# A change to a kernel

A Trainium2 kernel in raw Bass. Each change is traced through the code before it is run; then its result is given, and at the end why.

## The inputs

From the reference program:

~~~python
kernel_name = 'mk_conv_attn_hybrid_d2_conv_nchw128_r2_aab419'
~~~

The reference program's inputs, by name, type and shape:

~~~text
x: float32 [4, 64, 32, 32]
L0_conv_W_in_f: float32 [64, 256]
L0_conv_conv_w_f: float32 [128, 2]
L0_conv_conv_b_f: float32 [128]
L0_conv_W_x_f: float32 [128, 40]
L0_conv_W_dt_f: float32 [8, 128]
L0_conv_b_dt_f: float32 [128]
L0_conv_A_log_f: float32 [128, 16]
L0_conv_D_f: float32 [128]
L0_conv_W_out_f: float32 [128, 64]
L0_conv_W_in_b: float32 [64, 256]
L0_conv_conv_w_b: float32 [128, 2]
L0_conv_conv_b_b: float32 [128]
L0_conv_W_x_b: float32 [128, 40]
L0_conv_W_dt_b: float32 [8, 128]
L0_conv_b_dt_b: float32 [128]
L0_conv_A_log_b: float32 [128, 16]
L0_conv_D_b: float32 [128]
L0_conv_W_out_b: float32 [128, 64]
L0_conv_gn_gamma: float32 [64]
L0_conv_gn_beta: float32 [64]
L1_attn_Wq: float32 [64, 64]
L1_attn_Wk: float32 [64, 64]
L1_attn_Wv: float32 [64, 64]
L1_ffn_sigma: float32 [16]
L1_ffn_phi: float32 [2048, 16]
L1_ffn_M_u: float32 [4, 3, 64, 64]
L1_ffn_M_phi_plus: float32 [4, 16, 64, 64]
L1_ffn_M_phi_minus: float32 [4, 16, 64, 64]
L1_ffn_log_weights: float32 [4]
L1_ffn_gumbel: float32 [4]
~~~

## The kernel

This version passes the check below. Parts that the changes do not touch are left out, as marked.

~~~python
from contextlib import ExitStack
import concourse.bass as bass
from concourse import mybir
F32 = mybir.dt.float32
BF16 = mybir.dt.bfloat16
F32R = mybir.dt.float32r
ALU = mybir.AluOpType
ACT = mybir.ActivationFunctionType
AX = mybir.AxisListType
B = 4
C = 64
L = 1024
H = 512
D = 128
N = 16
R = 8
# ... lines 17 to 19 left out
DIRS = "fb"
DEEP = 4
PAIR = 4
DECAYS = 3
Y_LAG = 3
TILES = L // 128
SPANS = TILES // 2
SPAN = 2 * 128
EXPERTS = 4
# ... lines 29 to 36 left out
PARTS = 3
BC = 2 * N
DT_ROW = PARTS * BC
# ... lines 40 to 48 stand in the diff
        return
    engine.wait_ge(semaphore, count)
class Shared:
    pass
def attention_tensors(nc, ctx):
    def sb(name, shape, dt=F32):
        return ctx.enter_context(nc.sbuf_tensor(name, shape, dt))
    a = Shared()
    a.ident = sb("ident", [128, 128])
# ... lines 58 to 74 left out
def norm_tensors(nc, ctx):
    def sb(name, shape, dt=F32):
        return ctx.enter_context(nc.sbuf_tensor(name, shape, dt))
    g = Shared()
    g.cols = sb("gn_cols", [C, 2])
    g.both = sb("mixed_and_low", [128, L])
    g.mixed = g.both[0:C, :]
# ... lines 82 to 91 left out
def norm_squares(nc, act, g, b, junk, data):
    act.wait_ge(g.mixed_ready, b + 1)
    nc.scalar.activation(junk, data, ACT.Square, scale=GN_COUNT ** -0.5,
                         accum_out=g.sums[:, 1:2]).then_inc(g.squared_ready, 1)
# ... lines 96 to 115 left out
def norm_scale(nc, dve, g, b):
# ... lines 117 to 123 left out
    nc.vector.tensor_scalar(gn[:, 5:6], gn[:, 6:7], g.cols[:, 1:2], None, ALU.add).then_inc(g.ready, 1)
def norm_silu(nc, act, g, b):
    act.wait_ge(g.ready, b + 1)
    nc.scalar.activation(g.mixed[:, :], g.mixed[:, :], ACT.Silu, scale=g.gn[:, 4:5],
                         bias=g.gn[:, 5:6]).then_inc(g.act_ready, 1)
TOKEN_NORM = 5
def center_tokens(nc, dve, semaphore, count, v, cen, sq, small, lo=0, hi=TILES):
    v, cen, sq, small = v[:, lo:hi, :], cen[:, lo:hi, :], sq[:, lo:hi, :], small[:, :, lo:hi]
    def chain(step, instruction):
        instruction.then_inc(semaphore, 1)
        dve.wait_ge(semaphore, count + step)
# ... lines 135 to 139 left out
    nc.vector.tensor_scalar(small[:, 1, :], small[:, 1, :], 1.0 / C, LN_EPS, ALU.mult, ALU.add).then_inc(semaphore, 1)
def mamba_stage(nc, ins, a, g, e, x1):
    with ExitStack() as ctx:
        def sb(name, shape, dt=F32):
            return ctx.enter_context(nc.sbuf_tensor(name, shape, dt))
        def sem(name):
            return ctx.enter_context(nc.semaphore(name))
        x_pair = sb("x_pair", [2 * C, B, L + 1])
        x_flat = x_pair.rearrange("c b t -> c (b t)")
        packed_in = [sb(f"packed_in_{d}", [2 * C, 3, D]) for d in DIRS]
        w_in, taps, w_gate = ([p[:, j, :] for p in packed_in] for j in range(3))
        w_conv = [sb(f"w_conv_{d}", [2 * C, D]) for d in DIRS]
        packed_inner = [sb(f"packed_inner_{d}", [D, DT_ROW + R + C + N + 2]) for d in DIRS]
        w_x = [p[:, 0:DT_ROW + R] for p in packed_inner]
        w_out = [p[:, DT_ROW + R:DT_ROW + R + C] for p in packed_inner]
        a_log = [p[:, DT_ROW + R + C:DT_ROW + R + C + N] for p in packed_inner]
        cols = [p[:, DT_ROW + R + C + N:] for p in packed_inner]
# ... lines 157 to 163 stand in the diff
        bc_rows = nc.dram_tensor("bc_rows", (2, 2 * N, L), F32, kind="Internal").ap()
# ... lines 165 to 173 stand in the diff
        hidden = [sb(f"hidden_{i}", [D, L]) for i in range(DEEP)]
        b_wide = [sb(f"b_wide_{i}", [D, L]) for i in range(BC_DEEP)]
        c_wide = [sb(f"c_wide_{i}", [D, L]) for i in range(BC_DEEP)]
        drive = [sb(f"drive_{i}", [D, L]) for i in range(2)]
        prod = [sb(f"prod_{i}", [D, L]) for i in range(PAIR)]
        mixed = g.mixed
        xn_t = z_raw[0:C, :]
        cen, sq = (soft[:, j * H:(j + 1) * H].rearrange("p (i c) -> p i c", c=C) for j in range(2))
        xn = a.late[:, H:2 * H].rearrange("p (i c) -> p i c", c=C)
        ps_x = ctx.enter_context(nc.psum_tensor("ps_x", [128, L], F32))
        ps_d = ctx.enter_context(nc.psum_tensor("ps_d", [128, L], F32))
        ps_y = ctx.enter_context(nc.psum_tensor("ps_y", [128, L], F32))
        ps_w = ctx.enter_context(nc.psum_tensor("ps_w", [128, L], F32))
        names = """weights_in x_in z_taken consts w_conv_ready a_ready bc_out
# ... lines 188 to 200 stand in the diff
         ) = [sem(name) for name in names.split()]
        first_in = [sem(f"first_in_{d}") for d in DIRS]
        b_in = [sem(f"b_in_{i}") for i in range(BC_DEEP)]
        c_in = [sem(f"c_in_{i}") for i in range(BC_DEEP)]
        FIRST = 16 * 3, 16
        WEIGHTS = 16 * (2 * 3 + 1)
# ... lines 207 to 219 stand in the diff
            return own_states(last).index(s) % DECAYS
        def decay_freed(u, s, last=False):
            at = own_states(last).index(s) - DECAYS
            if at >= 0:
                return N * u + own_states(last)[at] + 1
            return N * (u - 1) + [p for p in own_states(False) if decay_slot(p) == at + DECAYS][-1] + 1
        def halves(t):
            return [t[:, h * H:(h + 1) * H] for h in range(L // H)]
        with nc.Block() as block:
            @block.sync
            def _(sp):
# ... lines 231 to 236 left out
                for i, d in enumerate(DIRS):
# ... lines 238 to 240 left out
                    sp.dma_start(w_dt[i][DT_ROW:DT_ROW + R, :], ins[f"W_dt_{d}"]).then_inc(weights_in, 16)
                    sp.dma_start(w_dt[i][DT_ROW + R:DT_ROW + R + 1, :], ins[f"b_dt_{d}"]).then_inc(weights_in, 16)
                sp.dma_start(g.cols[:, :], ins["gn_cols"]).then_inc(weights_in, 16)
# ... lines 244 to 254 left out
                def store_rows(u, i):
                    sp.wait_ge(dt_low_ready, u + 1)
                    at_least(sp, prod_ready, N * (u - 1))
                    sp.dma_start(bc_rows[i], dt_low[BC_ROW:BC_ROW + 2 * N, :]).then_inc(bc_out, 16)
                def drive_done(u, s):
                    if s in shared(u == 2 * B - 1):
# ... lines 261 to 279 stand in the diff
                        if s == 12 and u < 2 * B - 1:
                            store_rows(u + 1, 1 - i)
# ... lines 282 to 291 left out
            def _(pool):
                zeros = [x_pair[C:, :, 0:1], x_pair[0:C, :, L:], ident[:, :]]
                for i, part in enumerate(zeros):
                    nc.gpsimd.memset(part, 0.0).then_inc(consts, 1)
                    pool.wait_ge(consts, i + 1)
                nc.gpsimd.memset(dt_low[DT_ROW:, :], 1.0).then_inc(consts, 1)
# ... lines 298 to 303 left out
                for i, (part, value) in enumerate(((a.mask[:, :, :, :], 0.0), (a.mask_t[:, :, :, :], 0.0),
                                                   (e.quarter[:, :], 0.25))):
                    nc.gpsimd.memset(part, value).then_inc(a.zeros, 1)
# ... lines 307 to 320 left out
                nc.gpsimd.tensor_tensor(e.sigma4[:, :], e.sigma[:, :], e.quarter[:, :], ALU.pow).then_inc(e.softmax_ready, 1)
                def residual(b):
# ... lines 323 to 332 stand in the diff
                        for s in range(N):
                            n, k = u * N + s, i * N + s
                            pool.wait_ge(hidden_ready, n + 1)
                            pool.wait_ge(c_in[s % BC_DEEP], 16 * (u * (N // BC_DEEP) + s // BC_DEEP + 1))
                            at_least(pool, prod_summed, n - PAIR + 1)
# ... lines 338 to 346 stand in the diff
                                if i == 1 and s == 8:
                                    residual(b - 1)
# ... lines 349 to 351 left out
                            if i == 1 and last and s == 5:
                                pool.wait_ge(ln_step, TOKEN_NORM)
                                nc.gpsimd.tensor_tensor(a.small[:, 2, :], a.small[:, 1, :], a.minus_half[:, :],
# ... lines 355 to 361 stand in the diff
                batch(B - 1, last=True)
            @block.tensor
            def _(pe):
                def project(i, b, w, done, ps=ps_w):
                    for h, out in enumerate(halves(ps)):
                        mm = nc.tensor.matmul(out, w, x_flat[:, bass.ds(b * (L + 1) + i + h * H, H)], start=True, stop=True)
                    mm.then_inc(done, 1)
# ... lines 369 to 375 stand in the diff
                    scanned(u - 1, WIDE_SHARED[0])
                    project(i, b, w_conv[i][:, :], xp_ready)
# ... lines 378 to 384 stand in the diff
                    for h, out in enumerate(halves(ps_w)):
# ... lines 386 to 416 stand in the diff
                    for h, out in enumerate(halves(ps_y)):
                        for i in range(2):
                            mm = nc.tensor.matmul(out[0:C, :], w_out[i], halves(gated[i])[h],
                                                  start=(i == 0), stop=(i == 1))
                    mm.then_inc(out_ready, 1)
                def batch(b, first=False, last=False):
                    for i in range(2):
                        u = 2 * b + i
                        for s in range(N):
                            n, k = u * N + s, i * N + s
                            v, j, bv = u + 1, 1 - i, (b if i == 0 else b + 1)
                            ahead = not (last and i == 1)
# ... lines 429 to 441 stand in the diff
                                        pe.wait_ge(first_in[1], FIRST[1])
                                        pe.wait_ge(w_conv_ready, 2)
                                    if first and i == 1:
                                        pe.wait_ge(x_in, X_LOADS)
# ... lines 446 to 466 stand in the diff
                                                 x1[:, SPAN * delta + parity:SPAN * (delta + 1):2], ident[0:C, 0:C])
                    mm.then_inc(tok_psum, 1)
                def normed():
                    pe.wait_ge(xn_ready, 1)
                    pe.wait_ge(tok_ready, 1)
                    scanned(2 * B - 1, LAST_SHARE[-1])
                    for t in range(TILES):
                        mm = nc.tensor.transpose(ps_w[0:C, t * 128:(t + 1) * 128], xn[:, t, :], ident[:, :])
# ... lines 475 to 487 left out
                def values():
                    pe.wait_ge(k_ready, 1)
                    for t in range(TILES):
                        mm = nc.tensor.matmul(ps_w[:, t * C:(t + 1) * C], xn_t[:, t * 128:(t + 1) * 128], a.wv[:, :],
# ... lines 492 to 497 left out
                project(0, 0, w_conv[0][:, :], xp_ready)
                pe.wait_ge(weights_in, WEIGHTS)
# ... lines 500 to 508 stand in the diff
                batch(B - 1, last=True)
                for k in range(2 * N - Y_LAG, 2 * N):
                    sum_states(2 * N * (B - 1) + k, k)
# ... lines 512 to 514 left out
            def _(act):
                def take_z(u, i, first=False):
                    act.wait_ge(z_ready, u + 1)
                    if not first:
                        at_least(act, gate_ready, u)
# ... lines 520 to 528 stand in the diff
                    nc.scalar.activation(gate[i][:, :], z_raw[:, :], ACT.Silu).then_inc(gate_ready, 1)
                def norm_take(b):
                    act.wait_ge(out_ready, b + 1)
                    at_least(act, g.x1_ready, b)
                    at_least(act, g.rows_out, 16 * b)
                    nc.scalar.activation(mixed[:, :], ps_y[0:C, :], ACT.Copy, accum_out=g.sums[:, 0:1]).then_inc(g.mixed_ready, 1)
                def take_low(u, i):
# ... lines 536 to 538 left out
                    nc.scalar.activation(dt_low[BC_ROW:DT_ROW + R, :], ps_w[BC_ROW:DT_ROW + R, :],
                                         ACT.Copy).then_inc(dt_low_ready, 1)
                def softplus_exp(u, i, first=False, squared=0):
                    act.wait_ge(dt_psum_ready, u + 1)
                    at_least(act, g.squared_ready, squared)
# ... lines 544 to 550 stand in the diff
                    act.wait_ge(exp_ready, u + 2)
                    at_least(act, minus_one_ready, u - 1)
                    nc.scalar.activation(one_plus[:, :], soft[:, :], ACT.Identity, bias=1.0).then_inc(one_plus_ready, 1)
                    act.wait_ge(one_plus_ready, u + 1)
                    if not first:
                        act.wait_ge(gate_ready, u + 1)
                        nc.scalar.activation(z_raw[:, :], one_plus[:, :], ACT.Copy, bias=-1.0).then_inc(minus_one_ready, 1)
                    at_least(act, hidden_ready, N * (u - 1))
                    at_least(act, dtx_ready, u - 1)
                    nc.scalar.activation(dt[i][:, :], one_plus[:, :], ACT.Ln).then_inc(ln_ready, 1)
                def take_dt(u, i):
                    act.wait_ge(dt_summed, u)
                    nc.scalar.activation(dt[i][:, :], ps_w[:, :], ACT.Copy).then_inc(dt_ready, 1)
                def keep_dtx(u):
# ... lines 565 to 570 stand in the diff
                    nc.scalar.activation(decay[decay_slot(s, last)][:, :], dt[i][:, :], ACT.Exp,
                                         scale=a_neg[i][:, s:s + 1]).then_inc(decay_ready, 1)
                def shared_decay_of(u, i, s, taken, count):
                    act.wait_ge(taken, count)
                    nc.scalar.activation((ps_w if s in WIDE_SHARED else ps_d)[:, :], dt[i][:, :], ACT.Exp,
                                         scale=a_neg[i][:, s:s + 1]).then_inc(share_decay, 1)
                def batch(b, first=False, last=False):
                    for i in range(2):
                        u = 2 * b + i
                        v, j = u + 1, 1 - i
                        final = last and i == 1
                        for s in range(N):
# ... lines 583 to 596 stand in the diff
                                if s == 9:
                                    act.wait_ge(xnt_psum, 1)
                                    nc.scalar.activation(xn_t, ps_w[0:C, :], ACT.Copy).then_inc(xnt_ready, 1)
                                if s == 12:
                                    act.wait_ge(q_psum, 1)
                                    nc.scalar.activation(a.q_parts[:, :], ps_w[:, :], ACT.Copy,
                                                         scale=float(C) ** -0.5).then_inc(q_high_ready, 1)
                                if s == 15:
                                    act.wait_ge(k_psum, 1)
                                    nc.scalar.activation(a.k_high[:, :], ps_w[:, :], ACT.Copy).then_inc(k_high_ready, 1)
                                continue
                            if first and i == 0 and s == 1:
                                act.wait_ge(e.w_step, 2)
                                nc.scalar.activation(e.w[:, 2, :], e.w[:, 0, :], ACT.Exp,
                                                     bias=e.w[:, 1, 0:1]).then_inc(e.softmax_ready, 1)
                            if s == 2:
                                take_z(v, j, first=first and i == 0)
                                shared_decay_of(u, i, POOL_STATES[0], hidden_ready, u * N + POOL_STATES[0])
                                shared_decay_of(u, i, WIDE_SHARED[0], z_taken, v)
                            if s == 3:
                                if first and i == 0:
                                    act.wait_ge(z_kept, 1)
                                    nc.scalar.activation(gate[0][:, :], gate[0][:, :], ACT.Silu).then_inc(gate_ready, 1)
                                silu_gate(v, j)
                                if not first:
                                    if i == 0:
# ... lines 623 to 634 stand in the diff
                            if s == 10:
# ... lines 636 to 639 left out
                            if s == N - 1:
# ... lines 641 to 646 stand in the diff
                nc.scalar.preload_act_table_set("natural_log_exp_and_others")
                take_low(0, 0)
                act.wait_ge(a_log_ready, 2)
# ... lines 650 to 655 left out
                nc.scalar.activation(gate[0][:, :], ps_y[:, :], ACT.Copy).then_inc(z_kept, 1)
# ... lines 657 to 659 left out
                act.wait_ge(drive_ready, 1)
                keep_dtx(0)
# ... lines 662 to 667 stand in the diff
                batch(B - 1, last=True)
                norm_take(B - 1)
            @block.vector
            def _(dve):
                def first_dt():
                    dve.wait_ge(exp_ready, 2)
                    nc.vector.scalar_tensor_tensor(out=z_raw[:, :], in0=ps_w[:, :], scalar=0.0, in1=soft[:, :],
                                                   op0=ALU.max, op1=ALU.add).then_inc(sum_step, 1)
                    dve.wait_ge(one_plus_ready, 1)
                    dve.wait_ge(sum_step, 1)
                    nc.vector.scalar_tensor_tensor(out=z_raw[:, :], in0=one_plus[:, :], scalar=-1.0, in1=z_raw[:, :],
                                                   op0=ALU.add, op1=ALU.subtract).then_inc(sum_step, 1)
                    dve.wait_ge(ln_ready, 1)
# ... lines 681 to 702 stand in the diff
                    order = slice(None) if i == 0 else slice(None, None, -1)
                    if s in shared(final):
                        dve.wait_ge(share_decay, shared_before(u, s, final) + 1)
# ... lines 706 to 713 stand in the diff
                def center_x():
                    dve.wait_ge(tok_ready, 1)
                    center_tokens(nc, dve, ln_step, 0, a.tok, cen, sq, a.small)
                def norm_x():
                    dve.wait_ge(ln_rstd, 1)
                    nc.vector.tensor_tensor(xn, cen, a.small[:, 2, :].unsqueeze(2).to_broadcast([128, TILES, C]),
                                            ALU.mult).then_inc(xn_ready, 1)
                def split_q():
                    dve.wait_ge(q_high_ready, 1)
                    nc.vector.scalar_tensor_tensor(out=a.q_parts[C:, :], in0=ps_w[C:, :], scalar=float(C) ** -0.5,
# ... lines 724 to 732 left out
                def take_values():
                    dve.wait_ge(v_psum, 1)
                    nc.vector.tensor_copy(a.v_one[:, :, 0:C], ps_w[:, 0:H].rearrange("p (i c) -> p i c", i=TILES)
                                          ).then_inc(v_ready, 1)
                first_attention = {4: center_x, 6: norm_x, 13: split_q}
                def batch(b, first=False, last=False):
                    for i in range(2):
                        u = 2 * b + i
                        final = last and i == 1
                        if not (first and i == 0):
                            dve.wait_ge(dtx_kept, u + 1)
# ... lines 744 to 753 stand in the diff
                            if s == N - 2 and not final:
# ... lines 755 to 765 left out
                nc.vector.tensor_tensor(w_conv[0][:, :], w_in[0], taps[0], ALU.mult).then_inc(w_conv_ready, 1)
                dve.wait_ge(consts, CONSTS)
                dve.wait_ge(weights_in, WEIGHTS)
                for i in range(2):
                    nc.vector.tensor_scalar(a_log[i], a_log[i], A_LOG_MAX, None, ALU.min).then_inc(a_log_ready, 1)
                dve.wait_ge(first_in[1], FIRST[1])
                nc.vector.tensor_tensor(w_conv[1][:, :], w_in[1], taps[1], ALU.mult).then_inc(w_conv_ready, 1)
                dve.wait_ge(exp_ready, 1)
# ... lines 774 to 781 stand in the diff
                    batch(b)
# ... lines 783 to 787 left out
def attention_stage(nc, ins, a, g, e, x1, x2, u_all, u_high, u_low):
    with ExitStack() as ctx:
        def sb(name, shape, dt=F32):
            return ctx.enter_context(nc.sbuf_tensor(name, shape, dt))
        def sem(name):
            return ctx.enter_context(nc.semaphore(name))
        ident, small = a.ident, a.small
# ... lines 795 to 840 left out
        def halves(t):
            return [t[:, h * H:(h + 1) * H] for h in range(L // H)]
        with nc.Block() as block:
# ... lines 844 to 884 left out
            def _(pe):
# ... lines 886 to 894 left out
                def normed(b):
                    pe.wait_ge(xn_ready, b)
                    at_least(pe, k_ready, b - 1)
                    for i in range(TILES):
                        h, at = divmod(i * 128, H)
# ... lines 900 to 919 left out
                def scores(b, lo, hi):
# ... lines 921 to 923 left out
                    for c in range(lo, hi):
                        i, at, n = pieces[c]
# ... lines 926 to 972 left out
                def turn_back(b, d, rows, back):
                    half, at = divmod(SPAN * d, H)
# ... lines 975 to 981 left out
                def slot(b):
                    ahead, after = b + 1 < B, b + 2 < B
# ... lines 984 to 1049 left out
            def _(act):
# ... lines 1051 to 1105 left out
                def slot(b):
                    ahead, after = b + 1 < B, b + 2 < B
# ... lines 1108 to 1158 left out
            def _(dve):
# ... lines 1160 to 1210 left out
                def reduce(b, lo, hi):
                    for c in range(lo, hi):
                        i, at, n = pieces[c]
# ... lines 1214 to 1234 left out
                def output(b, d):
# ... lines 1236 to 1239 left out
                    for j in range(2):
                        last = nc.vector.scalar_tensor_tensor(out=x2[:, 2 * d + j, b, :], in0=got[:, j, 0:C],
# ... lines 1242 to 1244 left out
                def slot(b):
                    ahead, after = b + 1 < B, b + 2 < B
# ... lines 1247 to 1308 left out
def weight_tensors(nc, ctx):
    def sb(name, shape, dt=F32):
        return ctx.enter_context(nc.sbuf_tensor(name, shape, dt))
# ... lines 1312 to 1326 left out
def expert_tensors(nc, ctx, e):
    def sb(name, shape, dt=F32):
        return ctx.enter_context(nc.sbuf_tensor(name, shape, dt))
# ... lines 1330 to 1352 left out
        for half in (0, C):
# ... lines 1354 to 1358 left out
    for slot in range(2):
# ... lines 1360 to 1375 left out
def expert_weights(nc, dve, e):
# ... lines 1377 to 1388 left out
    at = 8 + EXPERTS - 1
# ... lines 1390 to 1398 left out
        which, i = divmod(j, EXPERTS)
# ... lines 1400 to 1445 left out
HEAD = 128
# ... lines 1447 to 1451 left out
def turn_tokens(nc, att, u_all, q, banks):
    for i in range(TILES):
        bank, at = divmod(128 * (i // 2), 2 * HEAD)
        mm = nc.tensor.transpose(banks[bank].rearrange("p (a i) -> p a i", a=2)[:, i % 2, at:at + 128],
                                 u_all[:, i, 2 * q:2 * q + 2, :].rearrange("p b c -> p (b c)"), att.ident[:, :])
# ... lines 1457 to 1464 left out
def add_out(nc, dst, w_block, data, first=False):
    return nc.tensor.matmul(dst, w_block, data, start=first, stop=True, skip_group_check=True)
def taps_and_residual(nc, att, e, x2, u_t, q):
# ... lines 1468 to 1470 left out
        add_out(nc, dst, w_block, data, first=bank not in cleared)
        cleared.add(bank)
    for a in range(2):
        for tap in range(AR_TAPS):
            parity = (a + tap) % 2
            back = (tap + parity - a) // 2
            def held(lo, hi):
# ... lines 1478 to 1490 left out
def expert_stage(nc, ins, att, e, x2, u_all, u_high, u_low, out):
# ... lines 1492 to 1497 left out
    with ExitStack() as ctx:
        def sb(name, shape, dt=F32):
            return ctx.enter_context(nc.sbuf_tensor(name, shape, dt))
        def sem(name):
            return ctx.enter_context(nc.semaphore(name))
# ... lines 1503 to 1687 left out
def kernel(**inputs):
# ... lines 1689 to 1695 left out
    for d in DIRS:
        w_in, conv_w, w_x = given[f"W_in_{d}"], given[f"conv_w_{d}"], given[f"W_x_{d}"]
# ... lines 1698 to 1721 left out
~~~

## The check

Each version is built for the chip and then run in the instruction-level simulator with its race detector on. The run must end, and the outputs must be finite and agree with the reference within bounds. A version can fail by a data race, a semaphore race, a deadlock, NaN or inf, wrong values, a read of memory that it has not written, or a refusal by the build. The simulator fills memory that was never written with NaN and refuses most reads of bytes that still belong to an earlier tile.

## Change 1, to the kernel above

~~~diff
--- before.py
+++ after.py
@@ -40,9 +40,11 @@
 BC_ROW = DT_ROW - BC
 BC_DEEP = 4
 POOL_STATES = (2, 3, 6, 9, 15)
+TURNED_STATES = (4, 7, 10)
 WIDE_SHARED = POOL_STATES[1:4]
 DRIVE_OF = {2: 0, 3: 1, 6: 0, 9: 1, 15: 0}
 SHARE = len(POOL_STATES)
+TURNED = len(TURNED_STATES)
 SHARE_AHEAD = 3
 def at_least(engine, semaphore, count):
     if isinstance(count, int) and count <= 0:
@@ -157,7 +159,7 @@
         w_dt = [sb(f"w_dt_{d}", [128, D]) for d in DIRS]
         a_neg = [sb(f"a_neg_{d}", [D, N]) for d in DIRS]
         ident = a.ident
-        xc = [sb(f"xc_{d}", [D, L]) for d in DIRS]
+        xc = sb("xc", [D, L])
         gate = [sb(f"gate_{d}", [D, L]) for d in DIRS]
         dt = [sb(f"dt_{d}", [D, L]) for d in DIRS]
         dtx = sb("dtx", [D, L])
@@ -165,9 +167,10 @@
         gated = [sb(f"gated_{d}", [D, L]) for d in DIRS]
         z_raw = sb("z_raw", [D, L])
         soft = sb("soft", [D, L])
-        rectified = sb("rectified", [D, L])
+        dtx_t = sb("dtx_t", [128, TILES, D])
+        drive_t = sb("drive_t", [128, TILES, D])
+        b_t = sb("b_t", [128, TILES, N])
         minus_ident = sb("minus_ident", [128, 128])
-        skip = [sb(f"skip_{d}", [D, D]) for d in DIRS]
         one_plus = a.late[:, 0:L]
         dt_low = g.both
         decay = [sb(f"decay_{i}", [D, L]) for i in range(DECAYS)]
@@ -188,13 +191,15 @@
             decay_ready drive_ready hidden_ready prod_ready prod_summed xp_ready xc_ready
             z_ready gate_ready xdb_ready dt_low_ready
             dt_psum_ready abs_ready exp_ready ln_ready relu_ready dt_ready dtx_ready dtx_kept gated_ready
-            out_ready a_log_ready one_plus_ready minus_one_ready dt_summed share_ready share_decay diag_ready minus_ready z_kept sum_step tok_psum tok_ready ln_step ln_rstd xn_ready
+            out_ready a_log_ready one_plus_ready minus_one_ready dt_summed share_ready share_decay skip_ready minus_ready z_kept sum_step
+            dtx_turned dtx_t_ready drive_t_ready drive_turned tok_psum tok_ready ln_step ln_rstd xn_ready
             xnt_psum xnt_ready q_psum q_high_ready q_ready k_psum k_high_ready k_ready v_psum v_ready"""
         (weights_in, x_in, z_taken, consts, w_conv_ready, a_ready, bc_out,
          decay_ready, drive_ready, hidden_ready, prod_ready, prod_summed, xp_ready, xc_ready,
          z_ready, gate_ready, xdb_ready, dt_low_ready,
          dt_psum_ready, abs_ready, exp_ready, ln_ready, relu_ready, dt_ready, dtx_ready, dtx_kept,
-         gated_ready, out_ready, a_log_ready, one_plus_ready, minus_one_ready, dt_summed, share_ready, share_decay, diag_ready, minus_ready, z_kept, sum_step,
+         gated_ready, out_ready, a_log_ready, one_plus_ready, minus_one_ready, dt_summed, share_ready, share_decay, skip_ready, minus_ready, z_kept, sum_step,
+         dtx_turned, dtx_t_ready, drive_t_ready, drive_turned,
          tok_psum, tok_ready, ln_step,
          ln_rstd, xn_ready, xnt_psum, xnt_ready, q_psum, q_high_ready, q_ready, k_psum, k_high_ready,
          k_ready, v_psum, v_ready,
@@ -207,13 +212,30 @@
         X_LOADS = 16 * 2
         CONSTS = 7
         AHEAD = 2
-        LAST_SHARE = POOL_STATES[2:3]
+        LAST_SHARE = (2, 6)
+        LAST_TURNED = (7,)
         def shared(last):
             return LAST_SHARE if last else POOL_STATES
+        def turned(last):
+            return LAST_TURNED if last else TURNED_STATES
         def driven_before(u, s, last=False):
+            return (N - SHARE - TURNED) * u + s - sum(p < s for p in shared(last) + turned(last))
+        def decayed_before(u, s, last=False):
             return (N - SHARE) * u + s - sum(p < s for p in shared(last))
         def shared_before(u, s, last=False):
             return SHARE * u + sum(p < s for p in shared(last))
+        def turned_before(u, s, last=False):
+            return TURNED * u + sum(p < s for p in turned(last))
+        def spread_order(last):
+            return [(i, s) for i in range(2) for s in range(N) if s not in turned(last and i == 1)]
+        SLOT_ORDER = (0, 1, 2, 3) * 2 + (0, 1, 2) + (0, 1, 2, 3) * 3 + (0, 1, 2)
+        def b_slot(i, s, last):
+            at = spread_order(last).index((i, s))
+            return SLOT_ORDER[at] if at < len(SLOT_ORDER) else at - len(SLOT_ORDER)
+        def b_loads(b, i, s, last):
+            slot = b_slot(i, s, last)
+            rank = sum(b_slot(j, p, last) == slot for j, p in spread_order(last) if (j, p) < (i, s))
+            return 16 * (b * SLOT_ORDER.count(slot) + rank + 1)
         def own_states(last):
             return [s for s in range(N) if s not in shared(last)]
         def decay_slot(s, last=False):
@@ -261,19 +283,23 @@
                         sp.wait_ge(share_ready, shared_before(u, s, u == 2 * B - 1) + 1)
                     else:
                         sp.wait_ge(drive_ready, driven_before(u, s, u == 2 * B - 1) + 1)
+                held = {}
                 def spread(wide, row, done):
                     sp.dma_start(wide[:, :], bass.AP(bc_rows.tensor, row * L, [[0, 128], [1, L]])).then_inc(done, 16)
                 def spread_b(u, i, s):
-                    if u or s >= BC_DEEP:
-                        drive_done(*divmod(u * N + s - BC_DEEP, N))
-                    spread(b_wide[s % BC_DEEP], i * 2 * N + s, b_in[s % BC_DEEP])
+                    slot = b_slot(i, s, u // 2 == B - 1)
+                    if slot in held:
+                        drive_done(*held[slot])
+                    held[slot] = u, s
+                    spread(b_wide[slot], i * 2 * N + s, b_in[slot])
                 def spread_c(u, i, s):
                     at_least(sp, prod_ready, u * N + s - BC_DEEP + 1)
                     spread(c_wide[s % BC_DEEP], i * 2 * N + N + s, c_in[s % BC_DEEP])
                 def unit(u, i):
                     sp.wait_ge(bc_out, 16 * (u + 1))
                     for s in range(N):
-                        spread_b(u, i, s)
+                        if s not in turned(u == 2 * B - 1):
+                            spread_b(u, i, s)
                         if u or s:
                             before, state = divmod(u * N + s - 1, N)
                             spread_c(before, before % 2, state)
@@ -323,10 +349,11 @@
                     pool.wait_ge(g.act_ready, b + 1)
                     nc.gpsimd.tensor_tensor(x1[:, bass.ds(b * L, L)], mixed[:, :], x_flat[0:C, bass.ds(b * (L + 1), L)],
                                             ALU.add).then_inc(g.x1_ready, 1)
-                def share(u, s):
-                    pool.wait_ge(dtx_kept, u + 1)
-                    pool.wait_ge(b_in[s % BC_DEEP], 16 * (u * (N // BC_DEEP) + s // BC_DEEP + 1))
-                    nc.gpsimd.tensor_tensor(drive[DRIVE_OF[s]][:, :], dtx[:, :], b_wide[s % BC_DEEP][:, :], ALU.mult).then_inc(share_ready, 1)
+                def share(b, i, s, last=False):
+                    slot = b_slot(i, s, last)
+                    pool.wait_ge(dtx_kept, 2 * b + i + 1)
+                    pool.wait_ge(b_in[slot], b_loads(b, i, s, last))
+                    nc.gpsimd.tensor_tensor(drive[DRIVE_OF[s]][:, :], dtx[:, :], b_wide[slot][:, :], ALU.mult).then_inc(share_ready, 1)
                 def batch(b, first=False, last=False):
                     for i in range(2):
                         u = 2 * b + i
@@ -338,9 +365,9 @@
                             nc.gpsimd.tensor_tensor(prod[k % PAIR][:, :], hidden[k % DEEP][:, :],
                                                     c_wide[s % BC_DEEP][:, :], ALU.mult).then_inc(prod_ready, 1)
                             if s + SHARE_AHEAD in shared(last and i == 1):
-                                share(u, s + SHARE_AHEAD)
+                                share(b, i, s + SHARE_AHEAD, last)
                             if s + SHARE_AHEAD - N in shared(last and i == 0) and not (last and i == 1):
-                                share(u + 1, s + SHARE_AHEAD - N)
+                                share(b + i, 1 - i, s + SHARE_AHEAD - N, last)
                             if not first:
                                 if i == 0 and s == 12:
                                     norm_rstd(nc, pool, g, a.minus_half, b - 1)
@@ -355,7 +382,7 @@
                                                         ALU.pow).then_inc(ln_rstd, 1)
                 pool.wait_ge(first_in[0], FIRST[0])
                 pool.wait_ge(x_in, X_LOADS)
-                share(0, POOL_STATES[0])
+                share(0, 0, POOL_STATES[0])
                 batch(0, first=True)
                 with pool.Fori(1, B - 1) as b:
                     batch(b)
@@ -369,7 +396,7 @@
                 def scanned(u, s):
                     pe.wait_ge(hidden_ready, N * u + s + 1)
                 def gate_in(u, i, b):
-                    pe.wait_ge(dtx_ready, u)
+                    pe.wait_ge(dtx_t_ready, 3 * u)
                     project(i, b, w_gate[i], z_ready)
                 def conv_in(u, i, b):
                     pe.wait_ge(z_taken, u)
@@ -378,7 +405,7 @@
                 def low_rank(u, i):
                     pe.wait_ge(xc_ready, u + 1)
                     for h, out in enumerate(halves(ps_w)):
-                        mm = nc.tensor.matmul(out[0:DT_ROW + R, :], w_x[i], halves(xc[i])[h], start=True, stop=True)
+                        mm = nc.tensor.matmul(out[0:DT_ROW + R, :], w_x[i], halves(xc)[h], start=True, stop=True)
                     mm.then_inc(xdb_ready, 1)
                 def dt_in(u, i):
                     pe.wait_ge(dt_low_ready, u + 1)
@@ -386,31 +413,46 @@
                         mm = nc.tensor.matmul(out, w_dt[i][DT_ROW:DT_ROW + R + 1, :],
                                               halves(dt_low)[h][DT_ROW:DT_ROW + R + 1, :], start=True, stop=True)
                     mm.then_inc(dt_psum_ready, 1)
-                def add_part(w, part, start=False, stop=False):
+                def add_part(w, part):
                     for h, out in enumerate(halves(ps_w)):
-                        mm = nc.tensor.matmul(out, w[:, :], halves(part)[h], start=start, stop=stop)
+                        mm = nc.tensor.matmul(out, w[:, :], halves(part)[h], start=False, stop=True, skip_group_check=True)
                     return mm
-                def add_rectified(u):
-                    pe.wait_ge(abs_ready, u + 1)
+                def add_exponential(u):
                     pe.wait_ge(relu_ready, u)
-                    add_part(ident, rectified, start=True)
-                def add_exponential(u):
                     pe.wait_ge(exp_ready, u + 2)
                     add_part(ident, soft)
                 def add_logarithm(u, i):
                     pe.wait_ge(minus_one_ready, u)
                     add_part(minus_ident, z_raw)
                     pe.wait_ge(ln_ready, u + 1)
-                    add_part(ident, dt[i], stop=True).then_inc(dt_summed, 1)
-                def skip_in(u, i):
-                    at_least(pe, gated_ready, u)
+                    add_part(ident, dt[i]).then_inc(dt_summed, 1)
+                def turn_dtx(u):
+                    def turn(half):
+                        for t in range(half * SPANS, (half + 1) * SPANS):
+                            mm = nc.tensor.transpose(ps_w[:, t * 128:(t + 1) * 128], dtx[:, t * 128:(t + 1) * 128], ident[:, :])
+                        mm.then_inc(dtx_turned, 1)
+                    pe.wait_ge(dtx_kept, u + 1)
+                    turn(1)
+                    for t in range(TILES):
+                        mm = nc.tensor.transpose(ps_w[:, t * C:(t + 1) * C], dt_low[BC_ROW:, t * 128:(t + 1) * 128],
+                                                 ident[BC_ROW:, BC_ROW:])
+                    mm.then_inc(dtx_turned, 1)
+                    pe.wait_ge(dtx_t_ready, 3 * u + 2)
+                    turn(0)
+                def turn_drive(u, s, last=False):
+                    scanned(u, s - 2)
+                    for half in range(2):
+                        pe.wait_ge(drive_t_ready, 2 * turned_before(u, s, last) + half + 1)
+                        for t in range(half * SPANS, (half + 1) * SPANS):
+                            mm = nc.tensor.transpose(ps_d[:, t * 128:(t + 1) * 128], drive_t[:, t, :], ident[:, :])
+                    mm.then_inc(drive_turned, 1)
+                def sum_states(n, k, seeded=None):
+                    pe.wait_ge(prod_ready, n + 1)
+                    if seeded is not None:
+                        pe.wait_ge(skip_ready, seeded + 1)
                     for h, out in enumerate(halves(ps_y)):
-                        nc.tensor.matmul(out, skip[i][:, :], halves(xc[i])[h], start=True, stop=False)
-                def sum_states(n, k):
-                    pe.wait_ge(prod_ready, n + 1)
-                    for h, out in enumerate(halves(ps_y)):
-                        mm = nc.tensor.matmul(out, ident[:, :], halves(prod[k % PAIR])[h], start=False,
-                                              stop=(k % N == N - 1))
+                        mm = nc.tensor.matmul(out, ident[:, :], halves(prod[k % PAIR])[h], start=False, stop=True,
+                                              skip_group_check=True)
                     mm.then_inc(prod_summed, 1)
                 def out_product(b):
                     pe.wait_ge(gated_ready, 2 * b + 2)
@@ -429,13 +471,16 @@
                             if s == Y_LAG:
                                 if i == 0 and not first:
                                     out_product(b - 1)
+                                if Y_LAG + 1 in turned(not ahead):
+                                    turn_drive(u, Y_LAG + 1, not ahead)
+                                if i == 0 and not first:
                                     conv_in(v, j, bv)
-                                    pe.wait_ge(g.mixed_ready, b)
-                                skip_in(u, i)
                             if s == 13 and ahead:
                                 add_logarithm(v, j)
                             if not (first and k < Y_LAG):
-                                sum_states(n - Y_LAG, (k - Y_LAG) % (2 * N))
+                                sum_states(n - Y_LAG, (k - Y_LAG) % (2 * N), u if s == Y_LAG else None)
+                            if s > Y_LAG and s + 1 in turned(not ahead):
+                                turn_drive(u, s + 1, not ahead)
                             if ahead:
                                 if s == 2:
                                     if first and i == 0:
@@ -446,21 +491,21 @@
                                     gate_in(v, j, bv)
                                 if s == Y_LAG and (i == 1 or first):
                                     conv_in(v, j, bv)
-                                if s == (7 if i == 1 or first else 5):
+                                if s == (7 if i == 1 or first else 6):
                                     scanned(u, WIDE_SHARED[1])
                                     low_rank(v, j)
                                 if s == 10:
                                     scanned(u, WIDE_SHARED[2])
                                     dt_in(v, j)
-                                if s == 11:
-                                    add_rectified(v)
                                 if s == 12:
                                     add_exponential(v)
+                                if s == N - 1:
+                                    turn_dtx(v)
                             elif s in first_attention:
                                 first_attention[s]()
                 def tokens():
                     pe.wait_ge(g.squared_ready, B - 1)
-                    pe.wait_ge(dtx_ready, 2 * B)
+                    pe.wait_ge(dtx_t_ready, 3 * 2 * B)
                     for t in range(TILES):
                         delta, parity = divmod(t, 2)
                         mm = nc.tensor.transpose(ps_w[:, t * C:(t + 1) * C],
@@ -500,9 +545,8 @@
                 low_rank(0, 0)
                 dt_in(0, 0)
                 project(0, 0, w_gate[0], z_ready, ps=ps_y)
-                pe.wait_ge(diag_ready, 2)
                 pe.wait_ge(minus_ready, 1)
-                pe.wait_ge(z_kept, 1)
+                turn_dtx(0)
                 batch(0, first=True)
                 with pe.Fori(1, B - 1) as b:
                     batch(b)
@@ -520,9 +564,13 @@
                     nc.scalar.activation(z_raw[:, :], ps_w[:, :], ACT.Copy).then_inc(z_taken, 1)
                 def silu_input(u, i):
                     act.wait_ge(xp_ready, u + 1)
-                    at_least(act, dtx_ready, u - 1)
-                    at_least(act, prod_summed, N * (u - 2) + 1)
-                    nc.scalar.activation(xc[i][:, :], ps_w[:, :], ACT.Silu, bias=cols[i][:, 0:1]).then_inc(xc_ready, 1)
+                    at_least(act, dtx_ready, u)
+                    at_least(act, skip_ready, u)
+                    nc.scalar.activation(xc[:, :], ps_w[:, :], ACT.Silu, bias=cols[i][:, 0:1]).then_inc(xc_ready, 1)
+                def skip_in(u, i, taken=0):
+                    at_least(act, gated_ready, u)
+                    at_least(act, g.mixed_ready, taken)
+                    nc.scalar.activation(ps_y[:, :], xc[:, :], ACT.Copy, scale=cols[i][:, 1:2]).then_inc(skip_ready, 1)
                 def silu_gate(u, i):
                     act.wait_ge(z_taken, u)
                     at_least(act, gated_ready, u - 1)
@@ -544,7 +592,7 @@
                     at_least(act, dt_summed, u - 1)
                     nc.scalar.activation(soft[:, :], ps_w[:, :], ACT.Abs).then_inc(abs_ready, 1)
                     if not first:
-                        nc.scalar.activation(rectified[:, :], ps_w[:, :], ACT.Relu).then_inc(relu_ready, 1)
+                        nc.scalar.activation(ps_w[:, :], ps_w[:, :], ACT.Relu).then_inc(relu_ready, 1)
                     act.wait_ge(abs_ready, u + 1)
                     nc.scalar.activation(soft[:, :], soft[:, :], ACT.Exp, scale=-1.0).then_inc(exp_ready, 1)
                 def softplus_ln(u, i, first=False):
@@ -565,6 +613,24 @@
                     act.wait_ge(dtx_ready, u + 1)
                     at_least(act, share_ready, SHARE * u)
                     nc.scalar.activation(dtx[:, :], ps_x[:, :], ACT.Copy).then_inc(dtx_kept, 1)
+                def take_turned(u):
+                    def take(n, half):
+                        act.wait_ge(dtx_turned, 3 * u + n + 1)
+                        nc.scalar.activation(dtx_t[:, half * SPANS:(half + 1) * SPANS, :].rearrange("p t d -> p (t d)"),
+                                             ps_w[:, half * H:(half + 1) * H], ACT.Copy).then_inc(dtx_t_ready, 1)
+                    at_least(act, drive_turned, TURNED * u)
+                    take(0, 1)
+                    act.wait_ge(dtx_turned, 3 * u + 2)
+                    nc.scalar.activation(b_t[:, :, :], ps_w[:, 0:H].rearrange("p (t c) -> p t c", c=C)[:, :, 0:N],
+                                         ACT.Copy).then_inc(dtx_t_ready, 1)
+                    take(2, 0)
+                def scale_drive(u, s, last=False):
+                    act.wait_ge(dtx_t_ready, 3 * u + 3)
+                    at_least(act, drive_turned, turned_before(u, s, last))
+                    for t in range(TILES):
+                        part = nc.scalar.activation(drive_t[:, t, :], dtx_t[:, t, :], ACT.Copy, scale=b_t[:, t, s:s + 1])
+                        if t % SPANS == SPANS - 1:
+                            part.then_inc(drive_t_ready, 1)
                 def decay_of(u, i, s, last=False):
                     act.wait_ge(dt_ready, u + 1)
                     at_least(act, hidden_ready, decay_freed(u, s, last))
@@ -583,14 +649,19 @@
                             t = s + AHEAD
                             if t < N and t not in shared(final):
                                 decay_of(u, i, t, final)
+                            if t in turned(final) and t != TURNED_STATES[0]:
+                                scale_drive(u, t, final)
                             if t == N and not final:
                                 decay_of(v, j, 0, last and i == 0)
                             if final:
+                                if s == 2:
+                                    shared_decay_of(u, i, LAST_SHARE[0], hidden_ready, u * N + LAST_SHARE[0])
                                 if s == 3:
+                                    skip_in(u, i)
                                     act.wait_ge(tok_psum, 1)
                                     nc.scalar.activation(a.tok[:, :, :].rearrange("p i c -> p (i c)"), ps_w[:, 0:H],
                                                          ACT.Copy).then_inc(tok_ready, 1)
-                                    shared_decay_of(u, i, LAST_SHARE[0], tok_ready, 1)
+                                    shared_decay_of(u, i, LAST_SHARE[1], tok_ready, 1)
                                 if s == 6:
                                     norm_silu(nc, act, g, b - 1)
                                     nc.scalar.preload_act_table_set("natural_log_exp_and_others")
@@ -623,12 +694,13 @@
                                         norm_take(b - 1)
                                     else:
                                         norm_silu(nc, act, g, b - 1)
+                                skip_in(u, i, taken=b if i == 0 else 0)
                                 silu_input(v, j)
                                 nc.scalar.preload_act_table_set("natural_log_exp_and_others")
                             if s == 4:
                                 shared_decay_of(u, i, WIDE_SHARED[1], xc_ready, v + 1)
                             if s == 6 and i == 0 and not first:
-                                norm_squares(nc, act, g, b - 1, rectified[0:C, :], mixed[:, :])
+                                norm_squares(nc, act, g, b - 1, soft[0:C, :], mixed[:, :])
                             if s == 7:
                                 take_low(v, j)
                                 shared_decay_of(u, i, WIDE_SHARED[2], dt_low_ready, v + 1)
@@ -641,6 +713,9 @@
                                 shared_decay_of(u, i, POOL_STATES[4], hidden_ready, u * N + POOL_STATES[4])
                                 keep_dtx(v)
                                 decay_of(v, j, 1, last and i == 0)
+                                take_turned(v)
+                                if TURNED_STATES[0] in turned(last and i == 0):
+                                    scale_drive(v, TURNED_STATES[0], last and i == 0)
                 nc.scalar.preload_act_table_set("silu_and_others")
                 act.wait_ge(weights_in, WEIGHTS)
                 silu_input(0, 0)
@@ -662,6 +737,8 @@
                 act.wait_ge(consts, CONSTS)
                 nc.scalar.activation(a.ident_r[:, :], ident[:, :], ACT.Copy).then_inc(a.idents, 1)
                 nc.scalar.activation(a.ident_bf[:, :], ident[:, :], ACT.Copy).then_inc(a.idents, 1)
+                take_turned(0)
+                scale_drive(0, TURNED_STATES[0])
                 batch(0, first=True)
                 with act.Fori(1, B - 1) as b:
                     batch(b)
@@ -681,22 +758,23 @@
                     dve.wait_ge(sum_step, 2)
                     nc.vector.tensor_tensor(dt[0][:, :], dt[0][:, :], z_raw[:, :], ALU.subtract).then_inc(dt_ready, 1)
                     dve.wait_ge(dt_ready, 1)
-                    nc.vector.tensor_tensor(ps_x[:, :], dt[0][:, :], xc[0][:, :], ALU.mult).then_inc(dtx_ready, 1)
+                    nc.vector.tensor_tensor(ps_x[:, :], dt[0][:, :], xc[:, :], ALU.mult).then_inc(dtx_ready, 1)
                     dve.wait_ge(dtx_ready, 1)
                 def dt_x(u, i):
                     dve.wait_ge(dt_ready, u + 1)
                     dve.wait_ge(dtx_kept, u)
                     dve.wait_ge(drive_ready, driven_before(u - 1, N - 2) + 1)
-                    nc.vector.tensor_tensor(ps_x[:, :], ps_w[:, :], xc[i][:, :], ALU.mult).then_inc(dtx_ready, 1)
+                    nc.vector.tensor_tensor(ps_x[:, :], ps_w[:, :], xc[:, :], ALU.mult).then_inc(dtx_ready, 1)
                 def gate_of(u, i, b):
                     dve.wait_ge(prod_summed, N * (u + 1))
                     dve.wait_ge(gate_ready, u + 1)
                     at_least(dve, out_ready, b if i == 0 else b - 1)
                     nc.vector.tensor_tensor(gated[i][:, :], ps_y[:, :], gate[i][:, :], ALU.mult).then_inc(gated_ready, 1)
-                def drive_step(u, s, final):
-                    at_least(dve, hidden_ready, u * N + s - (s - 1 in shared(final) and s - 1 in WIDE_SHARED))
-                    dve.wait_ge(b_in[s % BC_DEEP], 16 * (u * (N // BC_DEEP) + s // BC_DEEP + 1))
-                    nc.vector.tensor_tensor(ps_d[:, :], ps_x[:, :], b_wide[s % BC_DEEP][:, :], ALU.mult).then_inc(drive_ready, 1)
+                def drive_step(b, i, s, last):
+                    slot = b_slot(i, s, last)
+                    at_least(dve, hidden_ready, (2 * b + i) * N + s)
+                    dve.wait_ge(b_in[slot], b_loads(b, i, s, last))
+                    nc.vector.tensor_tensor(ps_d[:, :], ps_x[:, :], b_wide[slot][:, :], ALU.mult).then_inc(drive_ready, 1)
                 def scan_step(u, i, s, final):
                     n, k = u * N + s, i * N + s
                     at_least(dve, prod_ready, n - DEEP + 1)
@@ -706,8 +784,11 @@
                         dve.wait_ge(share_ready, shared_before(u, s, final) + 1)
                         left, right = (ps_w if s in WIDE_SHARED else ps_d), drive[DRIVE_OF[s]]
                     else:
-                        dve.wait_ge(decay_ready, driven_before(u, s, final) + 1)
-                        dve.wait_ge(drive_ready, driven_before(u, s, final) + 1)
+                        dve.wait_ge(decay_ready, decayed_before(u, s, final) + 1)
+                        if s in turned(final):
+                            dve.wait_ge(drive_turned, turned_before(u, s, final) + 1)
+                        else:
+                            dve.wait_ge(drive_ready, driven_before(u, s, final) + 1)
                         left, right = decay[decay_slot(s, final)], ps_d
                     nc.vector.tensor_tensor_scan(hidden[k % DEEP][:, order], left[:, order], right[:, order], 0.0, ALU.mult,
                                                  ALU.add).then_inc(hidden_ready, 1)
@@ -744,10 +825,8 @@
                         for s in range(N):
                             if first and i == 0 and s == 1:
                                 dve.wait_ge(dtx_kept, 1)
-                            if s in shared(final) and s in WIDE_SHARED:
-                                drive_step(u, s + 1, final)
-                            elif s not in shared(final) and not (s - 1 in shared(final) and s - 1 in WIDE_SHARED):
-                                drive_step(u, s, final)
+                            if s not in shared(final) + turned(final):
+                                drive_step(b, i, s, last)
                             scan_step(u, i, s, final)
                             if s == 1 and not (first and i == 0):
                                 gate_of(u - 1, 1 - i, b)
@@ -774,8 +853,6 @@
                 for i in range(2):
                     nc.vector.tensor_scalar(a_neg[i][:, :], a_neg[i][:, :], -1.0, None, ALU.mult).then_inc(a_ready, 1)
                 nc.vector.tensor_scalar(minus_ident[:, :], ident[:, :], -1.0, None, ALU.mult).then_inc(minus_ready, 1)
-                for i in range(2):
-                    nc.vector.tensor_scalar(skip[i][:, :], ident[:, :], cols[i][:, 1:2], None, ALU.mult).then_inc(diag_ready, 1)
                 first_dt()
                 batch(0, first=True)
                 with dve.Fori(1, B - 1) as b:
~~~

### Trace

**Step 1, inventory.**
- Constants: `TURNED_STATES` (4, 7, 10), `LAST_TURNED` (7,), `LAST_SHARE` (2, 6).
- SBUF: one `xc`; `rectified` and `skip` go; `dtx_t`, `drive_t`, `b_t` come.
- Semaphores: `diag_ready` becomes `skip_ready`; four new ones track the turned path.
- Counting: `driven_before`, `decayed_before`, `turned_before`, `b_slot`, `b_loads`.
- SP: `spread_b` skips turned states and uses `held`. Pool: `share` takes b, i, s.
- PE: `gate_in` waits on `dtx_t_ready`; `add_rectified` and `skip_in` go; `turn_dtx` (ps_w) and `turn_drive` (ps_d) come; sums use start=False.
- ACT: `skip_in` writes ps_y; Relu works in ps_w; `take_turned` and `scale_drive` come; norm junk moves to `soft`.
- DVE: `drive_step` skips turned states; scans of them wait on `drive_turned`.

**Step 2, space.** Removed per partition: 4096 + 4096 + 1024 = 9216 bytes. Added: 4096 + 4096 + 512 = 8704. The total shrinks.

**Step 3, slots of b_wide.** A normal batch has 2·13 = 26 spreads, and `SLOT_ORDER` has 8+3+12+3 = 26 entries, with slots 0, 1, 2 seven times and slot 3 five times. For i=0, states 0,1,2,3,5,6,8,9,11,12,13,14,15 take 0,1,2,3,0,1,2,3,0,1,2,0,1. For i=1 they take 2,3,0,1,2,3,0,1,2,3,0,1,2. The next batch's state 0 takes slot 0, held by state 13. In the last batch there are 28 spreads; the two past the end take slots 0 and 1. `b_loads` gives 16·(7b + rank + 1) for slots 0, 1, 2 and 16·(5b + rank + 1) for slot 3, and rank covers the extras. Does a share ahead into the last batch see another slot, since its `last` is False? For i=0 the first 13 entries agree in both orders. `held` needs Python integers for u; the visible SP code tests `u == 2 * B - 1` in Python. The caller is among lines left out.

**Step 4, can slot reuse deadlock?** SP at s=14 needs slot 0, held by 11, so `drive_ready` for 11, which needs scan 10. Scan 10 needs prod 6, and c for 12 was already issued. At s=15 slot 1 waits drive 12, hence scan 11 and prod 7. In the next unit state 3 takes slot 1 from share(15), which Pool runs after prod 12, with c 12 issued. State 5 takes slot 2 from state 0 of that unit, behind scan 15, which share(15) feeds. No circle.

**Step 5, ps_d.** `turn_drive(4)` waits `scanned(u, 2)`. Could scan 3 still want ps_d? State 3 is wide: left is ps_w, right is `drive[1]`. The same holds for 7 behind 6 and 10 behind 9; state 5 or 8 is scanned by then. State 5's `drive_step` waits `hidden_ready` ≥ 16u+5, so scan 4 has read ps_d. In the last unit state 2's decay goes to ps_d at hidden 16u+2, state 3's drive waits 16u+3, and 7 follows wide 6. Ordered, banks included.

**Step 6, turned data.** `dtx_turned` rises by 3 per unit: half 1 in bank 1, B/C rows in bank 0, then half 0 in bank 0 only after `dtx_t_ready` ≥ 3u+2, when b_t has been copied. ACT's bank 1 read meets PE in bank 0. Rows 64..127 of dt_low are B at 64..79, C, low rows 96..103, and ones from the Pool memset; `minus_ready` sits behind the ident fill and `dtx_kept` behind the low rows. `b_t` keeps columns 0:16 of each 64, which is B. No NaN enters. Overwrites: `keep_dtx(v)` and `take_low(v)` come after ACT saw the 3u+3 transposes; `gate_in(v)` waits 3(u+1). Tokens wait 24 = 3·8, which eight units supply.

**Step 7, drive_t counts.** Unit 0: scale 4 gives 1, 2; PE waits 1 then 2. Scale 7 waits `drive_turned` ≥ 1, PE waits 3, 4. Unit 7 has only state 7: `turned_before` = 21, PE waits 43, 44, and earlier units gave 42. Agreement. ACT orders scale 7 at s=5, PE turns at s=6; scale 10 at s=8, PE at s=9. ACT's s=7 `take_low` needs PE's `low_rank` at s=6 or 7, before PE waits for scale 10. Free of a cycle.

**Step 8, end of unit.** PE at s=15 waits `dtx_kept` v+1. ACT's copy waits share count 5(u+1), given by Pool after prod 12, and `dtx_ready` from DVE at s=14. Neither waits on PE's later sums: PE has already summed 12. At u=0 PE waits `dtx_kept` 1, from `keep_dtx(0)` ahead of `take_turned(0)`.

**Step 9, ps_y seed.** Sums add without start onto ACT-written data. The Trainium skill (PSUM page) states that ScalarE writes leave the written-bits alone, and a matmul without `first_mm` adds where they are set. Are they? `project(..., ps=ps_y)` sets all 128 partitions of both banks; `out_product` clears and resets quadrants 0 and 1 over all 512 columns, and its i=1 matmul adds. All set on every trip. `skip_in` waits `gated_ready` u and, for i=0, `mixed_ready` b; PE's first sum waits `skip_ready` u+1. At s=3 PE does `out_product` before that wait, so `norm_take` can finish. The final unit seeds before waiting for `tok_psum`.

**Step 10, xc single.** `silu_input(v)` waits `dtx_ready` v and `skip_ready` v, so DVE's product and the seed of u are finished. `low_rank(u)` lies before that product in the chain.

**Step 11, Relu in ps_w.** dt_in with start=True over 128 rows sets the bits; Relu writes fp32, and PE waits `relu_ready` u and `exp_ready` u+2. Value: relu + e − ((1+e)−1) + ln(1+e), as before. Is Abs, reading ps_w just ahead of Relu on ACT, unordered with the overwrite? No wait stands between them, while elsewhere this code waits its own `z_taken`, `xc_ready` and `skip_ready` before such overwrites. The Trainium skill (TensorE page) calls ScalarE's queue strict FIFO, and the measured same-engine hazard on the VectorE page is read after write; here the earlier access only reads, streaming ahead of the same addresses. Whether the detector flags it is not stated. It remains a residual risk.

**Step 12, soft as junk.** `norm_squares` at s=6 writes soft[0:64]; PE's read of soft for u ended before `dt_summed`, which ACT waited on. Later Abs sits behind `squared_ready`; the argument is in lines left out.

**Step 13, remaining counts.** Drives run 8 per unit; `decayed_before` keeps 11 per unit. dt_x waits state 14's drive, the last ps_x reader, as 15 is shared. Last-unit decay slots follow `own_states` indices 0..13, and fallbacks point to 13, 14, 12 of the earlier unit.

**Step 14, weighing.** No count, slot or bank fails. The riskiest new access is the in-place Relu; FIFO order behind Abs and `pe.wait_ge(relu_ready, u)` ahead of PE close it as far as the rules reach. The forecast is a pass, with a flagged ACT write-after-read race as the main alternative.

Verdict before the run: it passes the check (chance of passing: 69 in 100).

### Result

The version passed the check. It also gave the right result on a Trainium2 chip.

## Why change 1 passed

A near version failed with a data race:

~~~text
RaceCondition: Single-core race (core 0)
WRITE(ps_y) without proper synchronization with prior op READ(ps_y) which is Activation instruction #146, but this WRITE is only synchronized with Activation instructions through #141.
Prior Instruction I-2556 : ACT Activation wait:S[gn_rows_out]>=R[Activation_tmp_2553] out=[dt.float32@mixed_and_low_set:[[1024, 64], [1, 1024]], dt.float32@gn_sums_set:[[2, 64], [1, 1]]] in=[dt.float32@ps_y_set:[[1024, 64], [1, 1024]], 0, 1, 0] func=ActivationFunctionType.Copy  update:S[gn_mixed_ready]++1
[cut]
~~~

From that version to this one (the hunks that bear on the fault; 6 others are left out):

~~~diff
--- before.py
+++ after.py
@@ -566,7 +566,9 @@
                     act.wait_ge(xp_ready, u + 1)
                     at_least(act, dtx_ready, u)
+                    at_least(act, skip_ready, u)
                     nc.scalar.activation(xc[:, :], ps_w[:, :], ACT.Silu, bias=cols[i][:, 0:1]).then_inc(xc_ready, 1)
-                def skip_in(u, i):
+                def skip_in(u, i, taken=0):
                     at_least(act, gated_ready, u)
+                    at_least(act, g.mixed_ready, taken)
                     nc.scalar.activation(ps_y[:, :], xc[:, :], ACT.Copy, scale=cols[i][:, 1:2]).then_inc(skip_ready, 1)
                 def silu_gate(u, i):
@@ -693,5 +695,5 @@
                                     else:
                                         norm_silu(nc, act, g, b - 1)
-                                skip_in(u, i)
+                                skip_in(u, i, taken=b if i == 0 else 0)
                                 silu_input(v, j)
                                 nc.scalar.preload_act_table_set("natural_log_exp_and_others")
~~~

The easiest place to break was the write of `ps_y` by `skip_in`, now a ScalarE activation. In a middle batch at i=0, s=3, `norm_take(b - 1)` reads `ps_y[0:C, :]` and increments `g.mixed_ready`; right after it `skip_in` overwrites all of `ps_y`. The line that orders them is `at_least(act, g.mixed_ready, taken)` with `taken=b if i == 0 else 0`: `norm_take(b - 1)` is the b-th increment, so the wait covers exactly that read.

The near version called `skip_in(u, i)` without it. Its message names the pair: a WRITE of `ps_y` against the READ by Activation #146, whose text carries `update:S[gn_mixed_ready]++1`, while the write was synchronized only through #141. So the checker can ask for a semaphore wait even between two ACT instructions, a write after a read included; that comes from the message. Before the change PE seeded `ps_y` and had `pe.wait_ge(g.mixed_ready, b)`; the change removed that with the PE seed, and the wait had to move to ACT.

The near version also lacked `at_least(act, skip_ready, u)` before `xc` is overwritten. The message does not show that failing. The sums add correctly because TensorE left the bits of `ps_y` set, a rule of the PSUM page.

The trace in hindsight. The forecast was right. Step 9 decided it: it named the seed, the `mixed_ready` wait and the written-bits. It did not say that reader and writer share ACT's queue, which is the near version's race. Step 10 likewise names `skip_ready`.

Step 11 is not false: Abs does only read, and the step leaves open whether the detector flags the pair. The message adds that a same-queue write after a read can be reported, so the FIFO order that steps 11 and 14 lean on does not by itself satisfy the checker. `act.wait_ge(dt_psum_ready, u + 1)` puts the Relu behind `dt_in` and so behind the older readers of `ps_w`; between Abs and the Relu no wait is printed. The pass settles that the checker did not flag that pair, without showing why. The correct chip result is one observation.

Step 4's circles and step 3's counts recount correctly: slots 0, 1, 2 seven times, slot 3 five. Step 12 rested on left-out lines, step 3 partly.

To carry over. When a PSUM write moves from TensorE to ScalarE, carry its waits along, and check for an earlier ScalarE read of that buffer: the checker reported such a write after a read although both sit on one queue.
